# A change to a kernel

A Trainium2 kernel in Tile. Each change is traced through the code before it is run; then its result is given, and at the end why.

## The inputs

From the reference program:

~~~python
kernel_name = 'mk_decoder_preln_d2_seqx_r4_2c236e'
~~~

The reference program's inputs, by name, type and shape:

~~~text
x: float32 [2, 1024, 256]
ctx_768: float32 [2, 64, 192]
mask_BxS2_bk0: bool [2, 64]
L0_attn_ln1_g: float32 [256]
L0_attn_ln1_b: float32 [256]
L0_attn_wq: float32 [256, 256]
L0_attn_wk: float32 [256, 256]
L0_attn_wv: float32 [256, 256]
L0_attn_wo: float32 [256, 256]
L0_attn_bo: float32 [256]
L0_attn_ln2_g: float32 [256]
L0_attn_ln2_b: float32 [256]
L0_attn_w_ff1: float32 [256, 1024]
L0_attn_b_ff1: float32 [1024]
L0_attn_w_ff2: float32 [1024, 256]
L0_attn_b_ff2: float32 [256]
L0_attn_w_d: float32 [256, 256]
L0_attn_b_d: float32 [256]
L0_xattn_ln_x_g: float32 [192]
L0_xattn_ln_x_b: float32 [192]
L0_xattn_ln_l_g: float32 [256]
L0_xattn_ln_l_b: float32 [256]
L0_xattn_qn_g: float32 [64]
L0_xattn_kn_g: float32 [64]
L0_xattn_Wq: float32 [256, 256]
L0_xattn_Wkv: float32 [512, 192]
L0_xattn_Wlkv: float32 [512, 256]
L0_xattn_Wo: float32 [256, 256]
L0_xattn_bo: float32 [256]
L0_ffn_wf: float32 [256, 256]
L0_ffn_uf: float32 [256, 256]
L0_ffn_bf: float32 [256]
L0_ffn_wi: float32 [256, 256]
L0_ffn_ui: float32 [256, 256]
L0_ffn_bi: float32 [256]
L0_ffn_wc: float32 [256, 256]
L0_ffn_uc: float32 [256, 256]
L0_ffn_bc: float32 [256]
L0_ffn_wo: float32 [256, 256]
L0_ffn_uo: float32 [256, 256]
L0_ffn_bo: float32 [256]
L0_ffn_in_c: float32 [256]
L1_attn_Wqkv: float32 [16, 256, 48]
L1_attn_bqkv: float32 [16, 48]
L1_attn_Wout: float32 [256, 256]
L1_attn_bout: float32 [256]
L1_xattn_wq: float32 [256, 256]
L1_xattn_bq: float32 [256]
L1_xattn_wk: float32 [192, 256]
L1_xattn_bk: float32 [256]
L1_xattn_wv: float32 [192, 256]
L1_xattn_bv: float32 [256]
L1_xattn_wo: float32 [256, 256]
L1_xattn_bo: float32 [256]
L1_ffn_router_w: float32 [256, 8]
L1_ffn_w0_kernel: float32 [8, 256, 1368]
L1_ffn_w1_kernel: float32 [8, 256, 1368]
L1_ffn_wo_kernel: float32 [8, 1368, 256]
~~~

## The kernel

This version passes the check below. Parts that the changes do not touch are left out, as marked.

~~~python
from contextlib import ExitStack, contextmanager
from itertools import chain, zip_longest
import concourse.bass as bass
import concourse.tile as tile
from concourse import mybir
from concourse.masks import make_identity
from concourse._compat import with_exitstack
F32 = mybir.dt.float32
BF16 = mybir.dt.bfloat16
U8 = mybir.dt.uint8
AF = mybir.ActivationFunctionType
ALU = mybir.AluOpType
AX = mybir.AxisListType
P = 128
B, N, D = 2, 1024, 256
NT = B * N // P
TB = N // P
DC = D // P
CTX, CK, CP = 64, 192, 96
FF = 1024
EPS = 1e-5
NEG = -1e30
G, E, C, SG = 8, 8, 64, 256
HID = 1368
AWAY = 1024
# ... lines 26 to 38 left out
    plan, at = {}, 0
# ... lines 40 to 53 left out
        for name, (at, ch, cols) in plan.items()
    }
def drain(steps):
    for _ in steps:
        pass
class Core:
# ... lines 60 to 71 left out
    def t(self):
        return self.ps.tile([P, 512], F32, tag="t", bufs=self.count["t"], name="ps_t")
    def o(self):
        return self.ps.tile([P, 512], F32, tag="o", bufs=self.count["o"], name="ps_o")
    def small(self, shape, tag, bufs=4):
        return self.tiny.tile(shape, F32, tag=tag, bufs=bufs, name=tag)
    def evac(self, out, in_):
# ... lines 79 to 81 left out
        else:
            self.nc.scalar.copy(out, in_)
    def vec(self, name, i=0, parts=P):
        at = VEC[name][0] + i
        return self.vecs[:parts, at : at + 1]
    def affine(self, out, in_, scale, bias, kc):
        if kc % 2 == 0:
            self.nc.vector.tensor_scalar(out, in_, scale, bias, ALU.mult, ALU.add)
        else:
            self.nc.scalar.activation(out, in_, AF.Identity, bias=bias, scale=scale)
    def rsqrt(self, v, n, parts=P):
        nc = self.nc
        if n <= 8:
            y = self.small([P, n], f"rs_y{n}")
            nc.gpsimd.tensor_tensor(y[:parts], v, self.minus_half[:parts, :n], ALU.pow)
            return y
        sd = self.small([P, n], f"rs_sd{n}")
        y = self.small([P, n], f"rs_y{n}")
        t = self.small([P, n], f"rs_t{n}")
        nc.scalar.activation(sd[:parts], v, AF.Sqrt)
        nc.vector.reciprocal(y[:parts], sd[:parts])
        nc.vector.tensor_mul(t[:parts], y[:parts], y[:parts])
        nc.vector.tensor_mul(t[:parts], t[:parts], v)
        nc.vector.tensor_scalar(t[:parts], t[:parts], -0.5, 1.5, ALU.mult, ALU.add)
        nc.vector.tensor_mul(y[:parts], y[:parts], t[:parts])
        return y
    def ln_stats(self, rows, n, twice=False, parts=P):
        nc = self.nc
        st = self.small([P, n, 6], f"ln_st{n}")
        mv = self.small([P, n, 2], f"ln_mv{n}")
        for i in range(n):
            nc.vector.bn_stats(st[:parts, i, :], rows(i))
        for i in range(n):
            nc.vector.bn_aggr(mv[:parts, i, :], st[:parts, i, :])
        ve = self.small([P, n], f"ln_ve{n}")
        nc.vector.tensor_scalar_add(ve[:parts], mv[:parts, :, 1], EPS)
        r = self.rsqrt(ve[:parts], n, parts)
        if not twice:
            return mv, r
        u = self.small([P, n], f"ln_u{n}")
        nc.vector.tensor_mul(u[:parts], r[:parts], r[:parts])
        nc.vector.tensor_mul(u[:parts], u[:parts], mv[:parts, :, 1])
        nc.vector.tensor_scalar_add(u[:parts], u[:parts], EPS)
        r2 = self.rsqrt(u[:parts], n, parts)
        rr = self.small([P, n], f"ln_rr{n}")
        nc.vector.tensor_mul(rr[:parts], r2[:parts], r[:parts])
        return mv, r, rr
    def ln_apply(self, out, in_, mv, r, i):
        self.nc.vector.tensor_scalar(
            out, in_, mv[:, i, 0:1], r[:, i : i + 1], ALU.subtract, ALU.mult
        )
    def feature_major(self, rows, dst, put=None):
        for kc in range(DC):
            tb = self.t()
            for i in range(4):
                self.nc.tensor.transpose(tb[:, i * P : (i + 1) * P], rows(i)[:, kc * P : (kc + 1) * P], self.ident)
            if put is None:
                self.evac(dst[:, kc, :], tb)
            else:
                put(dst[:, kc, :], tb, kc)
# ... lines 142 to 144 left out
    def add_row(self, four, name):
        self.nc.gpsimd.tensor_tensor(four, four, self.row(name).unsqueeze(1).to_broadcast([P, 4, D]), ALU.add)
# ... lines 147 to 151 left out
def norm_rows(k, pool, x, g, twice=False, bufs=2):
    rows = lambda i: x[:, 4 * g + i, :]
    got = k.ln_stats(rows, 4, twice)
    r = got[-1]
    xh = pool.tile([P, 4, D], F32, tag="xh", bufs=bufs, name="xh")
    for i in range(4):
        k.ln_apply(xh[:, i, :], rows(i), got[0], r, i)
    return xh
class Linear:
# ... lines 161 to 170 left out
    def turned(self, rows, out, put):
        k = self.k
        for kc in range(DC):
            tb = k.t()
            for i in range(4):
                k.nc.tensor.transpose(tb[:, i * P : (i + 1) * P], rows[:, i, kc * P : (kc + 1) * P], k.ident)
            put(out[:, kc, :], tb, kc)
    def norm(self, b, half):
# ... lines 179 to 183 left out
        mv, r, rr = k.ln_stats(rows, 4, twice=True)
        xh = self.rows4("xh").rearrange("p (t d) -> p t d", d=D)
        for i in range(4):
            k.ln_apply(xh[:, i, :], rows(i), mv, rr, i)
        self.turned(
            xh, self.hT[b][:, :, half * 512 : (half + 1) * 512],
            lambda out, in_, kc: k.affine(out, in_, k.vec("ln1_g", kc), k.vec("ln1_b", kc), kc),
        )
        for i in range(4):
            k.ln_apply(self.h0[:, 4 * g + i, :], rows(i), mv, r, i)
    def keys(self, b):
        k, nc, w = self.k, self.k.nc, self.w
        scale = 64.0 ** -0.25
        hT = self.hT[b]
        kT = self.kT[b] = self.long("kT")
        for mc in range(DC):
# ... lines 200 to 209 left out
            m = k.small([P, 1], "k_m")
            nc.vector.tensor_reduce(m, s, AX.X, ALU.max, negate=True)
            nc.vector.tensor_scalar_mul(m, m, scale)
            nc.scalar.activation(
                kT[:, mc, :], s, AF.Exp, bias=m, scale=scale, accum_out=self.ksum[:, b, mc : mc + 1]
            )
        nc.vector.reciprocal(self.ksum[:, b, :], self.ksum[:, b, :])
# ... lines 217 to 230 left out
    def values(self, b):
        vr = self.vr[b] = self.own.tile([P, TB, D], F32, tag="vr", bufs=2, name="vr")
        for g in range(2):
            s = self.rows_of(b, g, "wv")
            self.k.nc.scalar.copy(vr[:, 4 * g : 4 * g + 4, :].rearrange("p t d -> p (t d)"), s)
    def queries(self, b):
        k, nc = self.k, self.k.nc
        scale = 64.0 ** -0.25
        qT = self.qT[b] = self.long("qT")
        for g in range(2):
# ... lines 241 to 243 left out
            m, sm = k.small([P, 16], "q_m"), k.small([P, 16], "q_s")
            nc.vector.tensor_reduce(m, s, AX.X, ALU.max)
            nc.vector.tensor_tensor(q3, s, m.unsqueeze(2).to_broadcast([P, 16, 64]), ALU.subtract)
            nc.scalar.activation(qe, qe, AF.Exp, scale=scale)
            nc.vector.tensor_reduce(sm, q3, AX.X, ALU.add)
            nc.vector.reciprocal(sm, sm)
            nc.vector.tensor_tensor(q3, q3, sm.unsqueeze(2).to_broadcast([P, 16, 64]), ALU.mult)
# ... lines 251 to 254 left out
    def context(self, b):
# ... lines 256 to 258 left out
        for at in range(0, TB, 4):
# ... lines 260 to 270 left out
        for pr in range(DC):
            for i in range(TB):
                nc.tensor.matmul(
                    t[:, pr * P : (pr + 1) * P],
                    lhsT=vr[:, i, pr * P : (pr + 1) * P],
                    rhs=krs[i // 4][:, i % 4, pr * P : (pr + 1) * P],
# ... lines 277 to 279 left out
        for hh in range(2):
            sl = slice(hh * 64, hh * 64 + 64)
            nc.vector.tensor_copy(c[sl, :, sl], t[sl, : DC * P].rearrange("p (r d) -> p r d", r=DC)[:, :, sl])
        t = k.t()
        for pr in range(DC):
            nc.tensor.matmul(
                t[:, pr * D : (pr + 1) * D], lhsT=c[:, pr, :], rhs=w["wo"][:, pr, :], start=True, stop=True
            )
        wc = self.wc[b] = self.own.tile([P, DC, D], F32, tag=f"wc{b}", bufs=1, name=f"wc{b}")
        sums = self.ksum[:, b, :]
        nc.vector.scalar_tensor_tensor(
            wc[:64, 0, :], t[:64, :D], sums[:64, 0:1], k.row("bo")[:64], ALU.mult, ALU.add
        )
        nc.vector.tensor_scalar_mul(wc[64:, 0, :], t[64:, :D], sums[64:, 0:1])
        nc.vector.tensor_scalar_mul(wc[:, 1, :], t[:, D:], sums[:, 1:2])
    def attend(self, b):
        k, nc = self.k, self.k.nc
        for g in range(2):
            s = k.s()
            for i in range(4):
                at = (4 * g + i) * P
                for pr in range(DC):
                    nc.tensor.matmul(
                        s[:, i * D : (i + 1) * D],
                        lhsT=self.qT[b][:, pr, at : at + P],
                        rhs=self.wc[b][:, pr, :],
                        start=(pr == 0),
                        stop=(pr == DC - 1),
# ... lines 308 to 310 left out
    def front(self, g):
# ... lines 312 to 314 left out
        mv, r = k.ln_stats(rows, 4)
        xh = self.four("xh").rearrange("p (t d) -> p t d", d=D)
        for i in range(4):
            k.ln_apply(xh[:, i, :], rows(i), mv, r, i)
        hT = self.ffT[g] = self.four("hT2").rearrange("p (c n) -> p c n", c=DC)
        self.turned(
            xh, hT, lambda out, in_, kc: k.affine(out, in_, k.vec("ln2_g", kc), k.vec("ln2_b", kc), kc)
        )
    def back(self, g):
# ... lines 324 to 337 left out
        for f2 in range(4):
            fT = self.pool.tile([P, 2, 512], F32, tag="fT", bufs=4, name="fT")
            for i in range(2):
                tb = k.t()
                fc = 2 * f2 + i
                for kc in range(DC):
                    nc.tensor.matmul(
                        tb,
# ... lines 346 to 350 left out
                nc.scalar.activation(fT[:, i, :], tb, AF.Gelu_apprx_tanh, bias=k.vec("b_ff1", fc))
# ... lines 352 to 365 left out
        oT = self.four("oT").rearrange("p (c n) -> p c n", c=DC)
        for dc in range(DC):
            nc.scalar.activation(
                oT[:, dc, :], out[:, dc * 512 : (dc + 1) * 512], AF.Identity, bias=k.vec("b_ff2", dc)
# ... lines 370 to 372 left out
        nc.vector.tensor_tensor(four, four, k.row("b_d").unsqueeze(1).to_broadcast([P, 4, D]), ALU.add)
        s = k.f()
        for i in range(4):
            for c in range(DC):
                nc.tensor.matmul(
                    s[:, i * D : (i + 1) * D],
                    lhsT=oT[:, c, i * P : (i + 1) * P],
# ... lines 380 to 385 left out
    def attention(self, own):
# ... lines 387 to 408 left out
        drain(self.back(0))
        self.attend(1)
    def rest(self):
        drain(self.back(1))
        for g in range(2, 4):
            self.front(g)
class Latent:
# ... lines 416 to 418 left out
    def __init__(self, k, x, wt, pool):
# ... lines 420 to 423 left out
        self.pair1 = tile("pair1", [P, P])
        self.pair1h = tile("pair1h", [P, P], BF16)
        self.ones_h = tile("ones_h", [P, P], BF16)
        self.ident_h = tile("ident_h", [P, P], BF16)
        nc.gpsimd.memset(self.pair1, 0.0)
        for hh in range(2):
            sl = slice(hh * 64, hh * 64 + 64)
            nc.gpsimd.memset(self.pair1[sl, sl], 1.0)
        nc.gpsimd.tensor_copy(self.pair1h, self.pair1)
        nc.gpsimd.memset(self.ones_h, 1.0)
        nc.gpsimd.tensor_copy(self.ident_h, k.ident)
        self.parts = []
        for i in range(2):
# ... lines 437 to 447 stand in the diff
        cr = tile("cr", [P, CK])
        nc.sync.dma_start(out=cr, in_=ctx)
        m8 = tile("m8", [P, B * CTX], U8)
        nc.sync.dma_start(out=m8, in_=mask[0].partition_broadcast(P))
        self.mrow = tile("mrow", [P, B, CTX])
        nc.vector.tensor_copy(self.mrow.rearrange("p b n -> p (b n)"), m8)
        nc.vector.tensor_scalar(self.mrow, self.mrow, 1.0, -NEG, ALU.subtract, ALU.mult)
        c8 = tile("c8", [P, B], U8)
        for hh in range(2):
            for b in range(B):
                nc.sync.dma_start(
                    out=c8[hh * 64 : hh * 64 + 64, b : b + 1],
# ... lines 460 to 463 left out
        nc.vector.tensor_scalar(self.mcol, self.mcol, 1.0, -NEG, ALU.subtract, ALU.mult)
# ... lines 465 to 468 left out
        mv, r = k.ln_stats(lambda i: cr, 1)
        nc.vector.tensor_scalar(cr, cr, mv[:, 0, 0:1], r[:, 0:1], ALU.subtract, ALU.mult)
        yield
        tb = k.t()
        for kc in range(2):
            nc.tensor.transpose(tb[:CP, kc * P : (kc + 1) * P], cr[:, kc * CP : (kc + 1) * CP], k.ident)
        xcT = tile("xcT", [CP, 2, B, 2, CTX])
        for kc in range(2):
            for d in range(2):
                k.affine(
                    xcT[:, kc, :, d, :],
                    tb[:CP, kc * P : (kc + 1) * P].rearrange("p (b n) -> p b n", b=B),
# ... lines 481 to 483 left out
        for b in range(B):
            tb = k.t()
            for kc in range(2):
                nc.tensor.matmul(
                    tb,
# ... lines 489 to 494 left out
            sq = pool.tile([P, D], F32, tag="cksq", bufs=2, name="cksq")
            nc.scalar.copy(kt, tb[:, :D])
            for hh in range(2):
                sl = slice(hh * 64, hh * 64 + 64)
                nc.vector.tensor_copy(
                    self.vbd[sl, b, :, hh, :],
                    tb[sl, D:].rearrange("p (r h d) -> p r h d", h=2, d=64)[:, :, hh, :],
                )
            yield
            nc.vector.tensor_mul(sq, kt, kt)
            ss = k.small([P, 4], "ss4")
            nc.vector.tensor_reduce(ss, sq.rearrange("p (h d) -> p h d", d=64), AX.X, ALU.add)
            nc.vector.tensor_scalar(ss, ss, 1.0 / 64, 1e-16, ALU.mult, ALU.max)
            ri = k.rsqrt(ss, 4)
            k3 = kt.rearrange("p (h d) -> p h d", d=64)
            nc.vector.tensor_tensor(k3, k3, ri.unsqueeze(2).to_broadcast([P, 4, 64]), ALU.mult)
            tb = k.t()
            for pr in range(2):
                nc.tensor.transpose(tb[:, pr * P : (pr + 1) * P], kt[:, pr * P : (pr + 1) * P], k.ident)
            for hh in range(2):
                sl = slice(hh * 64, hh * 64 + 64)
                nc.vector.tensor_scalar_mul(
                    self.kbd[sl, b, :, hh, :],
                    tb[sl, : 2 * P].rearrange("p (r d n) -> p r d n", r=2, d=2)[:, :, hh, :],
                    self.gk[sl],
                )
            yield
# ... lines 522 to 529 stand in the diff
                for i in range(4):
                    at = (kc * 4 + i) * P
                    nc.tensor.transpose(s[:, at : at + P], xh[:, i, kc * P : (kc + 1) * P], k.ident)
            for kc in range(DC):
                k.affine(
# ... lines 535 to 543 stand in the diff
                for kc in range(DC):
                    nc.tensor.matmul(
                        s[:, i * 512 : (i + 1) * 512],
                        lhsT=lnT[:, kc, (t + i) * P : (t + i + 1) * P],
                        rhs=w["qk"][:, kc, :],
                        start=(kc == 0),
                        stop=(kc == DC - 1),
                    )
# ... lines 552 to 559 stand in the diff
        vr = self.vr[b] = keep.tile([P, TB, D], F32, tag="vr", bufs=1, name="vr")
        for t in range(0, TB, 4):
            s = k.s()
            for i in range(4):
                for kc in range(DC):
                    nc.tensor.matmul(
                        s[:, i * D : (i + 1) * D],
                        lhsT=lnT[:, kc, (t + i) * P : (t + i + 1) * P],
                        rhs=w["v"][:, kc, :],
                        start=(kc == 0),
                        stop=(kc == DC - 1),
# ... lines 571 to 578 stand in the diff
                q3, q3, ri[:, t * 8 : (t + 4) * 8].unsqueeze(2).to_broadcast([P, 32, 64]), ALU.mult
            )
            yield
        for pr in range(2):
            u = 2 * b + pr
            for tiles, name, at, g in ((self.q, "qT", 0, self.gq), (self.kt, "kT", D, self.gk)):
                dst = tiles[u] = keep.tile([P, N], F32, tag=name, bufs=2, name=name)
                s = k.s()
                for t in range(TB):
                    nc.tensor.transpose(
                        s[:, t * P : (t + 1) * P], qk[:, t, at + pr * P : at + (pr + 1) * P], k.ident
                    )
                nc.scalar.activation(dst, s, AF.Copy, scale=g)
                if pr:
# ... lines 593 to 595 left out
    def maxima(self, u):
        k, nc, pool = self.k, self.k.nc, self.late
        b, pr = divmod(u, 2)
        q, kt = self.q[u], self.kt[u]
        part = pool.tile([P, 3, TB, 2], F32, tag="part", bufs=2, name="part")
        for j in range(2):
            s = k.s()
            for i in range(4):
                nc.tensor.matmul(
                    s[:, i * P : (i + 1) * P],
                    lhsT=q[:, (4 * j + i) * P : (4 * j + i + 1) * P],
                    rhs=self.kbd[:, b, pr].rearrange("p h n -> p (h n)"),
                    start=(i == 0),
                    stop=(i == 3),
                    skip_group_check=True,
                )
            s3 = s[:, :512].rearrange("p (g n) -> p g n", n=CTX)
            nc.vector.tensor_tensor(
                s3, s3, self.mrow[:, b].unsqueeze(1).to_broadcast([P, 8, CTX]), ALU.add
            )
            nc.vector.tensor_reduce(
                part[:, 2, 4 * j : 4 * j + 4, :].rearrange("p t h -> p (t h)"), s3, AX.X, ALU.max, negate=True
            )
            yield
        for qt in range(TB):
            for half in range(2):
                s = k.s()
                s3 = s.rearrange("p (h n) -> p h n", h=2)
                for hh in range(2):
                    rows = slice(hh * 64, hh * 64 + 64)
# ... lines 626 to 632 left out
                nc.vector.tensor_reduce(part[:, half, qt, :], s3, AX.X, ALU.max, negate=True)
                yield
        m = pool.tile([P, TB, 2], F32, tag="m", bufs=2, name="m")
        nc.vector.tensor_tensor(m, part[:, 0], part[:, 1], ALU.min)
        nc.vector.tensor_tensor(m, m, part[:, 2], ALU.min)
# ... lines 638 to 642 left out
    def augment(self, u):
        k, nc, pool = self.k, self.k.nc, self.late
        tb = k.t().bitcast(BF16)
        mp = self.parts[u % 2].rearrange("p t h c -> p t (h c)")
        for t in range(TB):
            nc.tensor.transpose(tb[:, t * P : (t + 1) * P], mp[:, t, :], self.ident_h)
        rows = self.rows[u] = pool.tile([P, N], BF16, tag="mrows", bufs=2, name="mrows")
        nc.vector.tensor_copy(rows, tb)
    def product(self):
        k, nc, pool = self.k, self.k.nc, self.late
        u, j, kk, first, last, pT, acc = self.waiting.pop(0)
        b, pr = divmod(u, 2)
        if first:
            self.o = k.o()
        if kk < TB:
            for hh in range(2):
                h = 2 * pr + hh
                nc.tensor.matmul(
                    self.o[hh * 64 : hh * 64 + 64, :],
                    lhsT=self.vr[b][:, kk, h * 64 : (h + 1) * 64],
                    rhs=pT[:, hh, :],
                    start=first,
                    stop=last,
                    skip_group_check=True,
                )
        else:
            nc.tensor.matmul(
                self.o, lhsT=self.vbd[:, b, pr].rearrange("p h d -> p (h d)"), rhs=pT[:, 0, :],
                start=first, stop=last, skip_group_check=True,
            )
            self.text_pT = pT
# ... lines 674 to 690 stand in the diff
        q, kt, rows = self.q[u], self.kt[u], self.rows[u]
        for j in range(2):
            cols = slice(j * 512, (j + 1) * 512)
            acc = pool.tile([P, 2, 512], F32, tag="acc", bufs=2, name="acc")
            for n, kk in enumerate([TB] + list(range(TB))):
                s = k.s()
                pT = pool.tile([P, 2, 512], F32, tag="pT", bufs=5, name="pT")
                if kk == TB:
                    nc.tensor.matmul(
                        s[:, :512], lhsT=self.kbd[:, b, pr].rearrange("p h n -> p (h n)"), rhs=q[:, cols],
                        start=True, stop=False,
                    )
                    nc.tensor.matmul(s[:, :512], lhsT=self.pair1h, rhs=rows[:, cols], start=False, stop=True)
                    nc.scalar.activation(pT[:, 0, :], s[:, :512], AF.Exp, bias=self.mcol[:, b : b + 1])
                else:
                    s3 = s.rearrange("p (h n) -> p h n", h=2)
                    for i in range(2):
                        for hh in range(2):
                            hr = slice(hh * 64, hh * 64 + 64)
                            nc.tensor.matmul(
                                s3[:, hh, :],
                                lhsT=self.ones_h[hr, :] if i else kt[hr, kk * P : (kk + 1) * P],
                                rhs=rows[hr, cols] if i else q[hr, cols],
                                start=(i == 0),
                                stop=(i == 1),
                            )
                    nc.scalar.activation(pT, s3, AF.Exp)
                    if n == 1:
                        before = pT
# ... lines 720 to 725 stand in the diff
                yield
    def finish(self, b):
        k, nc, x = self.k, self.k.nc, self.x
        for j in range(2):
            s = k.s()
            for i in range(4):
                for c in range(DC):
                    nc.tensor.matmul(
                        s[:, i * D : (i + 1) * D],
                        lhsT=self.oT[(b, j)][:, c, i * P : (i + 1) * P],
                        rhs=self.w["wo"][:, c, :],
                        start=(c == 0),
                        stop=(c == DC - 1),
                    )
            four = x[:, b * TB + 4 * j : b * TB + 4 * j + 4, :]
            nc.vector.tensor_tensor(four, four, s.rearrange("p (t d) -> p t d", t=4), ALU.add)
            yield
    def start(self, ctx, mask):
        text, prepare = self.text(ctx, mask), self.prepare(0)
        next(text)
# ... lines 746 to 748 left out
    def run(self, late):
        def drain(steps):
            for _ in steps:
                pass
        self.late, self.oT = late, {}
# ... lines 754 to 756 left out
        def max_step():
# ... lines 758 to 763 left out
            next(ahead)
            made += 1
            if i == n - 1:
                drain(ahead)
# ... lines 768 to 775 left out
        for u in range(units):
# ... lines 777 to 779 left out
            for i in range(n):
                if u == 2 and i == 4:
                    side = self.finish(0)
                if u != 0 or i < n - self.LEAD:
                    max_step()
                next(attend)
                next(side, None)
                if u + 1 < units and i == n - self.LEAD + 2:
                    self.augment(u + 1)
            drain(attend)
            if u == 0:
                drain(side)
                for _ in range(self.LEAD):
                    max_step()
# ... lines 794 to 800 stand in the diff
    xT = pool.tile([P, DC, B * N], F32, tag="xT", bufs=1, name="xT")
    for g in range(NT // 4):
        xh = norm_rows(k, pool, x, g)
        k.feature_major(lambda i: xh[:, i, :], xT[:, :, g * 512 : (g + 1) * 512])
    gb = pool.tile([P, 3, DC], F32, tag="gb", bufs=1, name="gb")
    for gi, (u, bias) in enumerate((("uf", "bf"), ("ui", "bi"), ("uc", "bc"))):
        for mc in range(DC):
            o = k.t()
            for kc in range(DC):
                nc.tensor.matmul(
                    o[:, 0:1],
                    lhsT=w[u][:, kc, mc * P : (mc + 1) * P],
# ... lines 813 to 816 left out
            nc.vector.tensor_add(gb[:, gi, mc : mc + 1], o[:, 0:1], k.vec(bias, mc))
    state = None
    for step in range(2):
        new = pool.tile([P, DC, N], F32, tag="state", bufs=2, name="state")
        for nb in range(2):
            cols = slice(nb * 512, (nb + 1) * 512)
            for mc in range(DC):
                gates = []
                for gi, (wn, un, bias) in enumerate((("wf", "uf", "bf"), ("wi", "ui", "bi"), ("wc", "uc", "bc"))):
# ... lines 826 to 838 left out
                    nc.scalar.activation(
                        gt, o, AF.Tanh if gi == 2 else AF.Sigmoid,
                        bias=k.vec(bias, mc) if step else gb[:, gi, mc : mc + 1],
# ... lines 842 to 849 left out
                else:
                    nc.vector.scalar_tensor_tensor(
                        new[:, mc, cols], f, k.vec("in_c", mc), i, ALU.mult, ALU.add
# ... lines 853 to 856 left out
        for t in range(NT):
            rows = slice((t % TB) * P, (t % TB + 1) * P)
# ... lines 859 to 870 left out
class Causal:
# ... lines 872 to 880 left out
        at = VEC["sq_b"][0]
# ... lines 882 to 892 left out
    def prepare(self, b):
# ... lines 894 to 898 left out
        for g in range(2):
            xh = norm_rows(k, pool, x, 2 * b + g, bufs=1)
# ... lines 901 to 903 left out
            for kc in range(DC):
                for i in range(4):
                    at = (kc * 4 + i) * P
                    nc.tensor.transpose(s[:, at : at + P], xh[:, i, kc * P : (kc + 1) * P], k.ident)
            nc.scalar.copy(xT[:, :, g * 512 : (g + 1) * 512], s.rearrange("p (c n) -> p c n", c=DC))
            yield
        for t in range(0, TB, 4):
# ... lines 911 to 920 left out
            nc.vector.tensor_tensor(
                vr[:, t : t + 4, :, :16],
                s.rearrange("p (t h d) -> p t h d", t=4, d=16),
                self.bv.rearrange("p (h d) -> p h d", d=16).unsqueeze(1).to_broadcast([P, 4, 16, 16]),
                ALU.add,
            )
            yield
    def project(self, u):
        k, nc, pool = self.k, self.k.nc, self.pool
        b, grp = divmod(u, 4)
        for name, tiles, bias, scale in (
            ("k", self.kt, k.vec("sk_b", grp), 1.0),
            ("q", self.q, self.qb[:, grp : grp + 1], 0.25),
        ):
# ... lines 935 to 945 left out
            nc.scalar.activation(dst, s, AF.Identity, bias=bias, scale=scale)
            yield
    def plan(self):
        b = []
        for j in range(2):
            for kk in list(range(4 * j, 4 * j + 4)) + list(range(4 * j)):
                b += [(j, kk, pr, max(0, kk * P - j * 512)) for pr in (1, 0)]
        left = [(qt, half, pr) for qt in range(TB) for half in range(qt // 4 + 1) for pr in range(2)]
        wide = lambda qt, half: min(512, (qt + 1) * P - half * 512)
        a = [None] * len(b)
        for i, (_, _, pr, q0) in enumerate(b):
            at = (i + self.LEAD) % len(b)
            pick = next(
                e for e in left if wide(*e[:2]) == 512 - q0 and e[2] != pr and (e[0] < 4) == (at < 8)
# ... lines 960 to 963 left out
    def maxima(self, u):
        k, nc, pool = self.k, self.k.nc, self.pool
        q, kt, m = self.q[u], self.kt[u], self.mneg[u % 2]
        part = pool.tile([P, 2, 4, 4], F32, tag="part", bufs=2, name="part")
        for qt, half, pr, n in self.a:
# ... lines 969 to 971 left out
            for hh in range(2):
                rows = slice((2 * pr + hh) * 32, (2 * pr + hh) * 32 + 32)
# ... lines 974 to 980 left out
            if at + n == (qt + 1) * P:
                nc.vector.tensor_tensor(
                    s3[:, :, n - P : n],
                    s3[:, :, n - P : n],
                    k.causal.unsqueeze(1).to_broadcast([P, 2, P]),
                    ALU.add,
                )
            two = slice(2 * pr, 2 * pr + 2)
            out = m[:, qt, two, AUG] if qt < 4 else part[:, half, qt - 4, two]
            nc.vector.tensor_reduce(out, s3[:, :, :n], AX.X, ALU.max, negate=True)
            yield
        nc.vector.tensor_tensor(m[:, 4:, :, AUG], part[:, 0], part[:, 1], ALU.min)
    def augment(self, u, half):
# ... lines 994 to 999 left out
        nc.vector.tensor_tensor(q, q, s[:, :512], ALU.add)
    def product(self):
# ... lines 1002 to 1006 left out
        cols = slice(q0, 512) if first else slice(mid, 512) if self.half else slice(q0, mid)
        for hh in range(4):
            nc.tensor.matmul(
# ... lines 1010 to 1014 left out
                skip_group_check=True,
# ... lines 1016 to 1020 left out
        if last:
            nc.scalar.copy(oS[:, grp, j * 512 : (j + 1) * 512], self.o)
    def attend(self, u):
# ... lines 1024 to 1029 left out
        for j, kk, pr, q0 in self.b:
            if pr:
                pts = {}
            pT = pts[pr] = self.late.tile([P, 2, 512], F32, tag="pT", bufs=7, name="pT")
            heads = []
            for hh in range(2):
                rows = slice((2 * pr + hh) * 32, (2 * pr + hh) * 32 + 32)
# ... lines 1037 to 1047 left out
            if kk >= 4 * j:
                nc.gpsimd.affine_select(
                    out=pT[:, :, q0 : q0 + P], in_=pT[:, :, q0 : q0 + P], compare_op=ALU.is_ge,
                    fill=0.0, base=0, pattern=[[0, 2], [1, P]], channel_multiplier=-1,
# ... lines 1052 to 1054 left out
            if pr == 0:
# ... lines 1056 to 1058 left out
    def finish(self, b):
        k, nc, pool, x = self.k, self.k.nc, self.pool, self.x
        oS = self.oS[b]
        for t in range(0, TB, 2):
            s = k.s()
            for i in range(2):
                for grp in range(4):
                    at = i * 512 + grp * P
                    nc.tensor.transpose(s[:, at : at + P], oS[:, grp, (t + i) * P : (t + i + 1) * P], k.ident)
            s3 = s.rearrange("p (t h d) -> p t h d", t=2, d=32)
            rd = k.small([P, 2, 16], "rd")
            nc.vector.reciprocal(rd, s3[:, :, :, AUG])
            y = self.late.tile([P, 2, D], F32, tag="y", bufs=1, name="y")
            nc.vector.tensor_tensor(
                y.rearrange("p t (h d) -> p t h d", d=16),
                s3[:, :, :, :16],
                rd.unsqueeze(3).to_broadcast([P, 2, 16, 16]),
                ALU.mult,
            )
            yield
            s = k.s()
            for c in range(DC):
                for i in range(2):
                    at = (c * 2 + i) * P
                    nc.tensor.transpose(s[:, at : at + P], y[:, i, c * P : (c + 1) * P], k.ident)
            yT = self.late.tile([P, DC, 2 * P], F32, tag="yT", bufs=2, name="yT")
            nc.scalar.copy(yT.rearrange("p c n -> p (c n)"), s[:, :512])
            yield
            for i in range(2):
                for c in range(DC):
                    nc.tensor.matmul(
                        s[:, 512 + i * D : 512 + (i + 1) * D],
                        lhsT=yT[:, c, i * P : (i + 1) * P],
                        rhs=self.w["wo"][:, c, :],
                        start=(c == 0),
                        stop=(c == DC - 1),
                    )
            two = x[:, b * TB + t : b * TB + t + 2, :]
            nc.vector.tensor_tensor(two, two, s[:, 512:].rearrange("p (t d) -> p t d", t=2), ALU.add)
            yield
# ... lines 1099 to 1101 left out
    def run(self, late):
        self.late = late
        def drain(steps):
            for _ in steps:
                pass
# ... lines 1107 to 1109 left out
        def max_step():
# ... lines 1111 to 1116 left out
            next(ahead)
            made += 1
            if i == n - 1:
                drain(ahead)
# ... lines 1121 to 1124 left out
        for u in range(units):
# ... lines 1126 to 1129 left out
            for i in range(n):
                if u == 4 and i == 4:
                    side = self.finish(0)
# ... lines 1133 to 1135 left out
                next(attend)
                if i in (10, 14):
                    next(project, None)
                if i % 3 == 2:
                    next(side, None)
# ... lines 1141 to 1144 left out
            drain(attend)
            drain(project)
            if u <= 1:
                drain(side)
        while self.waiting:
            self.product()
        drain(side)
        drain(self.finish(1))
class Cross:
    def __init__(self, k, x, wt, pool):
# ... lines 1155 to 1160 left out
        for base, step, mult in ((0, -16, 1), (15, 16, -1)):
            nc.gpsimd.affine_select(
                out=self.own, in_=self.own, compare_op=ALU.is_ge, fill=0.0, base=base,
                pattern=[[step, 8], [0, CTX]], channel_multiplier=mult,
# ... lines 1165 to 1169 left out
        self.to_heads = tile("to_heads", [P, 8, 32])
        nc.gpsimd.memset(self.to_heads, 0.0)
        flat = self.to_heads.rearrange("p j n -> p (j n)")
        for hh in range(2):
            for at in (hh, hh + 16):
                nc.gpsimd.memset(flat[hh * 64 : hh * 64 + 64, at : at + 239 : 34], 1.0)
        self.to_rows = tile("to_rows", [P, DC, 8, 16])
        nc.gpsimd.memset(self.to_rows, 1.0)
        for q in range(4):
            part = self.to_rows[q * 32 : q * 32 + 32]
            for sign in (1, -1):
                nc.gpsimd.affine_select(
                    out=part, in_=part, compare_op=ALU.is_ge, fill=0.0, base=0,
                    pattern=[[-8 * sign, DC], [-sign, 8], [0, 16]], channel_multiplier=sign,
                )
        self.parts = []
        for hh in range(2):
# ... lines 1187 to 1190 left out
        at = VEC["xq_b"][0]
        nc.vector.tensor_scalar_mul(self.qb, k.vecs[:, at : at + 2], 0.25)
        self.q, self.xh = {}, {}
    def text(self, ctxT):
# ... lines 1195 to 1209 left out
        for b in range(B):
# ... lines 1211 to 1228 left out
            for c in range(DC):
                nc.vector.scalar_tensor_tensor(
                    self.keys[:, b, c],
                    s[:, c * CTX : (c + 1) * CTX].unsqueeze(1).to_broadcast([P, 8, CTX]),
                    k.vec("xk_b", c), self.own, ALU.add, ALU.mult,
                )
            for hh in range(2):
                rows = slice(hh * 64, hh * 64 + 64)
                of = lambda t: t.rearrange("p (c g h d) -> p c g h d", c=DC, h=2, d=16)[:, :, :, hh, :]
                nc.vector.tensor_tensor(
                    self.values[rows, b, :, :, hh, :], of(s[rows, 512 : 512 + D]), of(bv[rows]), ALU.add
                )
            yield
    def norm(self, u):
        k, nc, pool = self.k, self.k.nc, self.pool
        four = self.x[:, 4 * u : 4 * u + 4, :]
        st = k.small([P, 4, 6], "st", 2)
        mv = k.small([P, 4, 2], "mv", 2)
        ve = k.small([P, 4], "ve", 2)
        for i in range(4):
            nc.vector.bn_stats(st[:, i, :], four[:, i, :])
            if i % 2:
                yield
        for i in range(4):
            nc.vector.bn_aggr(mv[:, i, :], st[:, i, :])
        nc.vector.tensor_scalar_add(ve, mv[:, :, 1], EPS)
        r = k.rsqrt(ve, 4)
        yield
        xh = self.xh[u] = pool.tile([P, 4, D], F32, tag="xh", bufs=2, name="xh")
        for i in range(4):
            k.ln_apply(xh[:, i, :], four[:, i, :], mv, r, i)
# ... lines 1260 to 1263 left out
    def front(self, u):
        k, nc, pool = self.k, self.k.nc, self.pool
        b = u // 2
        xh = self.xh.pop(u)
        s = k.s()
        for kc in range(DC):
            for i in range(4):
                at = (kc * 4 + i) * P
                nc.tensor.transpose(s[:, at : at + P], xh[:, i, kc * P : (kc + 1) * P], k.ident)
        xT = pool.tile([P, DC, 512], F32, tag="xT", bufs=2, name="xT")
        nc.scalar.copy(xT, s.rearrange("p (c n) -> p c n", c=DC))
# ... lines 1275 to 1286 left out
        nc.vector.tensor_scalar(q[:, 0, :], s[:, :512], k.vec("xq_b", 0), 0.25, ALU.add, ALU.mult)
        nc.scalar.activation(q[:, 1, :], s[:, 512:], AF.Identity, bias=self.qb[:, 1:2], scale=0.25)
        yield
        m = pool.tile([P, 4, 16], F32, tag="m", bufs=2, name="m")
        for i in range(4):
# ... lines 1292 to 1300 left out
            nc.vector.tensor_reduce(
                m[:, i, :], s.rearrange("p (h n) -> p h n", n=CTX), AX.X, ALU.max, negate=True
            )
            if i == 3:
                mp = self.parts[u % 2]
                for part in range(3):
                    nc.vector.tensor_copy(mp[:, :, :, part], m)
                    if part < 2:
                        nc.vector.tensor_tensor(m, m, mp[:, :, :, part], ALU.subtract)
            yield
    def back(self, u):
# ... lines 1312 to 1314 left out
        tb = k.t().bitcast(BF16)
        mp = self.parts[u % 2].rearrange("p t h d -> p t (h d)")
        for c in range(DC):
            for i in range(4):
                at = (c * 4 + i) * P
                nc.tensor.transpose(tb[:, at : at + P], mp[:, i, c * P : (c + 1) * P], self.ident_h)
        rows = pool.tile([P, DC, 512], BF16, tag="mrows", bufs=2, name="mrows")
        nc.vector.tensor_copy(rows.rearrange("p c n -> p (c n)"), tb)
        yield
        pTs = []
        for c in range(DC):
            pair = [k.s(), k.s()]
            for i in range(2):
                for g in range(4):
                    gr = slice(g * 32, g * 32 + 32)
# ... lines 1330 to 1342 left out
        s, sums = k.s(), k.t()
# ... lines 1344 to 1353 left out
        nc.scalar.copy(os.rearrange("p c n -> p (c n)"), s)
        yield
        for c in range(DC):
            for g in range(4):
                for t in range(4):
                    nc.tensor.matmul(
                        sums[t * 32 : t * 32 + 32, :P],
                        lhsT=self.to_heads[:, 4 * c + g, :],
# ... lines 1362 to 1365 left out
        rs = pool.tile([P, P], F32, tag="rs", bufs=2, name="rs")
        nc.vector.reciprocal(rs, sums[:, :P])
# ... lines 1368 to 1370 left out
        for c in range(DC):
            for t in range(4):
                tr = slice(t * 32, t * 32 + 32)
                at = t % 2 * 512 + c * P
                nc.tensor.matmul(
                    pair[t // 2][:, at : at + P],
                    lhsT=self.to_rows[tr, c].rearrange("p h d -> p (h d)"),
                    rhs=rs[tr, :],
# ... lines 1379 to 1381 left out
        for i in range(2):
            of = lambda v: v[:, :, i * D : (i + 1) * D].rearrange("p c (t n) -> p c t n", n=P)
            nc.vector.tensor_tensor(
                of(yT), of(os), pair[i].rearrange("p (t m n) -> p m t n", t=2, n=P)[:, :DC], ALU.mult
# ... lines 1386 to 1398 left out
        nc.vector.tensor_tensor(four, four, s.rearrange("p (t d) -> p t d", t=4), ALU.add)
        yield
    def run(self, ctxT, moe):
        def drain(steps):
            for _ in steps:
                pass
# ... lines 1405 to 1408 left out
        next(text)
        drain(self.norm(0))
        drain(text)
        front = self.front(0)
        next(front)
        next(front)
        drain(self.norm(1))
        drain(front)
        before = iter(())
        for u in range(units):
# ... lines 1419 to 1422 left out
            for step in order if u else order.replace("r", ""):
                next({"b": back, "f": front, "n": norm, "o": before, "r": route, "c": choose}[step], None)
            for steps in (front, norm):
                drain(steps)
            before = back
        drain(before)
        drain(route)
        drain(choose)
# ... lines 1431 to 1434 left out
class Experts:
    def __init__(self, k, pool, x, xn, w0, w1, wo, router):
# ... lines 1437 to 1445 left out
        self.rank, self.base = tile("rank", [P, TB, E]), tile("base", [P, TB, E])
        nc.gpsimd.iota(self.rank, pattern=[[0, TB], [-1, E]], base=E, channel_multiplier=0,
                       allow_small_or_imprecise_dtypes=True)
        nc.gpsimd.iota(self.base, pattern=[[0, TB], [C, E]], base=AWAY, channel_multiplier=0,
                       allow_small_or_imprecise_dtypes=True)
        self.iota = [tile(f"iota{i}", [P, E * C]) for i in range(2)]
        nc.gpsimd.iota(self.iota[0], pattern=[[1, E * C]], base=AWAY, channel_multiplier=0,
                       allow_small_or_imprecise_dtypes=True)
        nc.gpsimd.iota(self.iota[1].rearrange("p (q h c) -> p q h c", h=2, c=C),
                       pattern=[[2 * C, E // 2], [-C, 2], [1, C]], base=AWAY + C, channel_multiplier=0,
# ... lines 1456 to 1476 left out
    def scores(self, u, pool):
        k, nc = self.k, self.k.nc
        four = self.x[:, 4 * u : 4 * u + 4, :]
        st = pool.tile([P, 4, 6], F32, tag="r_st", bufs=1, name="r_st")
        mv = pool.tile([P, 4, 2], F32, tag="r_mv", bufs=1, name="r_mv")
        ve = pool.tile([P, 4], F32, tag="r_ve", bufs=1, name="r_ve")
        for i in range(4):
            nc.vector.bn_stats(st[:, i, :], four[:, i, :])
            if i == 1:
                yield
        for i in range(4):
            nc.vector.bn_aggr(mv[:, i, :], st[:, i, :])
        nc.vector.tensor_scalar_add(ve, mv[:, :, 1], EPS)
        yield
        r = k.rsqrt(ve, 4)
        yield
        for i in range(4):
            k.ln_apply(self.xn[:, 4 * u + i, :], four[:, i, :], mv, r, i)
# ... lines 1495 to 1501 left out
        nc.scalar.copy(xT, s.rearrange("p (c n) -> p c n", c=DC))
# ... lines 1503 to 1513 left out
        nc.scalar.copy(self.lg[:, 4 * u : 4 * u + 4, :].rearrange("p t e -> p (t e)"), t[:, : 4 * E])
        yield
    def choose(self, b, pool):
        k, nc = self.k, self.k.nc
        mine = slice(b * TB, (b + 1) * TB)
# ... lines 1519 to 1522 left out
        bc = lambda v: v.unsqueeze(2).to_broadcast([P, TB, E])
        d, e, tmp, m1, m2 = r("d"), r("e"), r("tmp"), r("m1"), r("m2")
        mx, sm = r1("mx"), r1("sm")
        nc.vector.tensor_reduce(mx, lg, AX.X, ALU.max)
        nc.vector.tensor_tensor(d, lg, bc(mx), ALU.subtract)
        nc.scalar.activation(e, d, AF.Exp)
        nc.vector.scalar_tensor_tensor(tmp, d, 0.0, self.rank, ALU.is_equal, ALU.mult)
        nc.vector.tensor_reduce(sm, tmp, AX.X, ALU.max)
# ... lines 1531 to 1533 left out
        def before(mask):
            tb = k.t()
            out = tb[:, : TB * E].rearrange("p (g h e) -> p h g e", h=2, e=E)
            nc.tensor.matmul(out[:, 0], lhsT=k.strict, rhs=flat(mask)[:, 0], start=True, stop=True)
            nc.tensor.matmul(out[:, 1], lhsT=k.strict, rhs=flat(mask)[:, 1], start=True, stop=False)
            nc.tensor.matmul(out[:, 1], lhsT=k.ones, rhs=flat(mask)[:, 0], start=False, stop=True)
            return tb, tb[:, : TB * E].rearrange("p (t e) -> p t e", e=E)
        tb, out1 = before(m1)
        tot = tb[:, TB * E : TB * E + 4 * E].rearrange("p (g e) -> p g e", e=E)
        nc.tensor.matmul(tot, lhsT=k.ones, rhs=flat(m1)[:, 0], start=True, stop=False)
        nc.tensor.matmul(tot, lhsT=k.ones, rhs=flat(m1)[:, 1], start=False, stop=True)
        rest = d
        nc.vector.scalar_tensor_tensor(rest, m1, 0.0, e, ALU.is_equal, ALU.mult)
        nc.vector.tensor_reduce(gates[1], rest, AX.X, ALU.max)
        nc.vector.tensor_tensor(tmp, rest, bc(gates[1]), ALU.is_equal)
        nc.vector.tensor_mul(tmp, tmp, self.rank)
        nc.vector.tensor_reduce(sm, tmp, AX.X, ALU.max)
# ... lines 1551 to 1554 left out
        def place(out, m, slot):
            nc.vector.scalar_tensor_tensor(m, out, float(C), m, ALU.is_lt, ALU.mult)
# ... lines 1557 to 1577 left out
    def combine(self, cp, cT, t):
# ... lines 1579 to 1586 left out
        tb = k.t()
# ... lines 1588 to 1593 left out
    def run_in(self, pool, out, held):
# ... lines 1595 to 1623 left out
        with tc.tile_pool(name="moe_hid", bufs=1) as hp:
            for e in range(E):
# ... lines 1626 to 1644 left out
                for sp in range(2):
                    o = k.o()
                    for i in range(2):
                        st = 2 * sp + i
# ... lines 1649 to 1684 left out
def decoder_kernel(ctx: ExitStack, tc: tile.TileContext, a, out):
    nc = tc.nc
    const = ctx.enter_context(tc.tile_pool(name="const", bufs=1))
# ... lines 1688 to 1698 left out
    k.ones = const.tile([P, P], F32, tag="ones", name="ones")
    nc.gpsimd.memset(k.ones, 1.0)
    k.ones_row = k.ones[0:1, :]
    k.minus_half = const.tile([P, 8], F32, tag="minus_half", name="minus_half")
# ... lines 1703 to 1782 left out
    for name, (at, ch, cols) in plan.items():
# ... lines 1784 to 1794 left out
def _arrays(i):
    import numpy as np
    i = {n: np.asarray(v) for n, v in i.items()}
    A, X, R, S, Y, M = "L0_attn_", "L0_xattn_", "L0_ffn_", "L1_attn_", "L1_xattn_", "L1_ffn_"
    wqkv = i[S + "Wqkv"].transpose(1, 0, 2)
    bqkv = i[S + "bqkv"]
    sq, sk, sv = (wqkv[:, :, n * 16 : n * 16 + 16].reshape(D, D) for n in range(3))
# ... lines 1802 to 1811 left out
    for n, (at, cols) in VEC.items():
        v = vec[n].reshape(cols, -1).T
        vecs[: v.shape[0], at : at + cols] = v
    row = {
        "bo": i[A + "bo"], "b_d": i[A + "b_d"], "xa_bo": i[X + "bo"],
        "cell_bo": i[R + "bo"], "bout": i[S + "bout"], "xb_bo": i[Y + "bo"], "sv_b": bv, "xv_b": i[Y + "bv"],
    }
# ... lines 1819 to 1859 left out
~~~

## The check

Each version is built for the chip and then run in the instruction-level simulator with its race detector on. The run must end, and the outputs must be finite and agree with the reference within bounds. A version can fail by a data race, a semaphore race, a deadlock, NaN or inf, wrong values, a read of memory that it has not written, or a refusal by the build. The simulator fills memory that was never written with NaN and refuses most reads of bytes that still belong to an earlier tile. Tile gives a tile its slot at its first write; tiles of one tag take their slots in the order in which the code first writes them, while other ready work may be reordered; a deadlock over slots is found when the kernel is built. The race detector takes semaphore waits and drains, with what follows from them, as order. Queue order serves between TensorE's matmuls and transposes, except in the row-tile case below; on another engine it does not order a compute instruction's write after an earlier compute instruction's read, whatever the distance. It also counts as data races, when nothing orders them, two engines on one PSUM bank and 32-partition quadrant, reads included; two matmuls from different row tiles of one tiling mode into one bank and quadrant; and two Pool instructions in which different Q7 cores both read or both write the same 16 partitions, the cores being counted from each operand's start partition. A wait on an engine's compute instruction covers its earlier compute instructions. Most reads of SBUF or PSUM bytes last written under another tensor's name are refused, padding included.

## Change 1, to the kernel above

~~~diff
--- before.py
+++ after.py
@@ -437,11 +437,24 @@
             m = tile(f"mparts{i}", [P, TB, 2, 64], BF16)
             nc.gpsimd.memset(m, 0.0)
             self.parts.append(m)
+        self.to_heads = tile("to_heads", [P, 48])
+        nc.gpsimd.memset(self.to_heads, 0.0)
+        nc.gpsimd.memset(self.to_heads[:, 16:32], 1.0)
+        self.to_rows = tile("to_rows", [P, 2, 64])
+        nc.gpsimd.memset(self.to_rows, 1.0)
+        for q in range(4):
+            part = self.to_rows[q * 32 : q * 32 + 32]
+            for sign in (1, -1):
+                nc.gpsimd.affine_select(
+                    out=part, in_=part, compare_op=ALU.is_ge, fill=0.0, base=0,
+                    pattern=[[-16 * sign, 2], [0, 64]], channel_multiplier=sign,
+                )
         self.gk = k.vec("kn_g")
         self.gq = tile("gq", [P, 1])
         nc.vector.tensor_scalar_mul(self.gq, k.vec("qn_g"), 0.125)
         self.q, self.kt, self.vr, self.rows = {}, {}, {}, {}
         self.waiting = []
+        self.undivided = None
     def text(self, ctx, mask):
         k, nc, pool, w = self.k, self.k.nc, self.pool, self.w
         tile = lambda name, shape, dt=F32: pool.tile(shape, dt, tag=name, bufs=1, name=name)
@@ -522,8 +535,31 @@
     def prepare(self, b):
         k, nc, pool, x, w = self.k, self.k.nc, self.pool, self.x, self.w
         lnT = pool.tile([P, DC, N], F32, tag="lnT", bufs=1, name="lnT")
+        st, mv = k.small([P, TB, 6], "pr_st", 1), k.small([P, TB, 2], "pr_mv", 1)
+        u, rr, nm = (k.small([P, TB], f"pr_{n}", 1) for n in ("u", "rr", "nm"))
+        for i in range(TB):
+            nc.vector.bn_stats(st[:, i, :], x[:, 8 * b + i, :])
+            if i == 3:
+                yield
+        for i in range(TB):
+            nc.vector.bn_aggr(mv[:, i, :], st[:, i, :])
+        nc.vector.tensor_scalar_add(u, mv[:, :, 1], EPS)
+        r = k.rsqrt(u, TB)
+        yield
+        nc.vector.tensor_mul(u, r, r)
+        nc.vector.tensor_mul(u, u, mv[:, :, 1])
+        nc.vector.tensor_scalar_add(u, u, EPS)
+        r2 = k.rsqrt(u, TB)
+        yield
+        nc.vector.tensor_mul(rr, r2, r)
+        nc.vector.scalar_tensor_tensor(nm, mv[:, :, 0], -1.0, rr, ALU.mult, ALU.mult)
         for g in range(2):
-            xh = norm_rows(k, pool, x, 2 * b + g, twice=True, bufs=1)
+            xh = pool.tile([P, 4, D], F32, tag="xh", bufs=1, name="xh")
+            for i in range(4):
+                j = 4 * g + i
+                nc.scalar.activation(
+                    xh[:, i, :], x[:, 8 * b + j, :], AF.Identity, bias=nm[:, j : j + 1], scale=rr[:, j : j + 1]
+                )
             yield
             s = k.s()
             for kc in range(DC):
@@ -535,9 +571,10 @@
                     lnT[:, kc, g * 512 : (g + 1) * 512], s[:, kc * 512 : (kc + 1) * 512],
                     k.vec("ln_l_g", kc), k.vec("ln_l_b", kc), kc,
                 )
-            yield
+        yield
         qk = pool.tile([P, TB, 512], F32, tag="qk", bufs=1, name="qk")
-        ss = pool.tile([P, TB * 8], F32, tag="ss", bufs=2, name="ss")
+        ss = pool.tile([P, TB * 8], F32, tag="ss", bufs=1, name="ss")
+        ri = pool.tile([P, TB * 8], F32, tag="ri", bufs=1, name="ri")
         for t in range(0, TB, 2):
             s = k.s()
             for i in range(2):
@@ -552,8 +589,11 @@
             sq = pool.tile([P, 1024], F32, tag="sq", bufs=1, name="sq")
             nc.scalar.activation(sq, s, AF.Square)
             nc.scalar.copy(qk[:, t : t + 2, :].rearrange("p t n -> p (t n)"), s)
-            nc.vector.tensor_reduce(
-                ss[:, t * 8 : (t + 2) * 8], sq.rearrange("p (h d) -> p h d", d=64), AX.X, ALU.add
+            two = ss[:, t * 8 : (t + 2) * 8]
+            nc.vector.tensor_reduce(two, sq.rearrange("p (h d) -> p h d", d=64), AX.X, ALU.add)
+            nc.vector.tensor_scalar(two, two, 1.0 / 64, 1e-16, ALU.mult, ALU.max)
+            nc.gpsimd.tensor_tensor(
+                ri[:, t * 8 : (t + 2) * 8], two, k.minus_half[:, 0:1].to_broadcast([P, 16]), ALU.pow
             )
             yield
         keep = self.late if b else pool
@@ -571,8 +611,6 @@
                     )
             nc.scalar.copy(vr[:, t : t + 4, :].rearrange("p t d -> p (t d)"), s)
             yield
-        nc.vector.tensor_scalar(ss, ss, 1.0 / 64, 1e-16, ALU.mult, ALU.max)
-        ri = k.rsqrt(ss, TB * 8)
         for t in range(0, TB, 4):
             q3 = qk[:, t : t + 4, :].rearrange("p t (h d) -> p (t h) d", d=64)
             nc.vector.tensor_tensor(
@@ -674,17 +712,36 @@
         if not last:
             return
         sums = k.t()
-        nc.tensor.matmul(sums, lhsT=self.pair1, rhs=self.text_pT[:, 0, :], start=True, stop=False, skip_group_check=True)
-        for hh in range(2):
-            nc.tensor.matmul(
-                sums[hh * 64 : hh * 64 + 64, :], lhsT=k.ones[:, :64], rhs=acc[:, hh, :],
-                start=False, stop=True, skip_group_check=True,
-            )
+        for i in range(3):
+            lhsT = (self.pair1[:, 48:80], self.to_heads[:, 16:48], self.to_heads[:, 0:32])[i]
+            rhs = (self.text_pT[:, 0, :], acc[:, 0, :], acc[:, 1, :])[i]
+            for t in range(4):
+                nc.tensor.matmul(
+                    sums[t * 32 : t * 32 + 32, :P], lhsT=lhsT, rhs=rhs[:, t * P : (t + 1) * P],
+                    start=(i == 0), stop=(i == 2),
+                )
         if pr == 0:
             self.oT[(b, j)] = pool.tile([P, 2, 512], F32, tag=f"oT{j}", bufs=1, name=f"oT{j}")
-        rs = pool.tile([P, 512], F32, tag="rs", bufs=2, name="rs")
-        nc.vector.reciprocal(rs, sums)
-        nc.vector.tensor_tensor(self.oT[(b, j)][:, pr, :], self.o, rs, ALU.mult)
+        out = self.oT[(b, j)][:, pr, :]
+        nc.scalar.copy(out, self.o)
+        rs = pool.tile([P, P], F32, tag="rs", bufs=2, name="rs")
+        nc.vector.reciprocal(rs, sums[:, :P])
+        self.undivided = (out, rs)
+    def divide(self):
+        if self.undivided is None:
+            return
+        k, nc = self.k, self.k.nc
+        out, rs = self.undivided
+        self.undivided = None
+        tb = k.t()
+        for t in range(4):
+            tr = slice(t * 32, t * 32 + 32)
+            nc.tensor.matmul(
+                tb[:, t * P : (t + 1) * P],
+                lhsT=self.to_rows[tr].rearrange("p h d -> p (h d)"), rhs=rs[tr, :],
+                start=True, stop=True,
+            )
+        nc.vector.tensor_tensor(out, out, tb, ALU.mult)
     def attend(self, u):
         k, nc, pool = self.k, self.k.nc, self.late
         b, pr = divmod(u, 2)
@@ -720,6 +777,7 @@
                     else:
                         add = nc.gpsimd if n % 2 else nc.vector
                         add.tensor_tensor(acc, before if n == 2 else acc, pT, ALU.add)
+                self.divide()
                 self.waiting.append((u, j, kk, n == 0, n == TB, pT, acc))
                 if len(self.waiting) > self.LAG:
                     self.product()
@@ -794,7 +852,10 @@
         while self.waiting:
             self.product()
         drain(side)
-        drain(self.finish(1))
+        finish = self.finish(1)
+        next(finish)
+        self.divide()
+        drain(finish)
 def recurrent_cell(k, x, wt, pool):
     nc = k.nc
     w = views(wt, W_CELL)
~~~

### Trace

1. The hunks, in order.
- `__init__`: new SBUF tiles `to_heads` [128, 48] and `to_rows` [128, 2, 64], written on GpSimd; new state `self.undivided`.
- `prepare`, norm: `norm_rows` is replaced by statistics over 8 row blocks (tags `pr_st`, `pr_mv`, `pr_u`, `pr_rr`, `pr_nm`, and `rs_y8` through `k.rsqrt(u, TB)`); `xh` is now written by ScalarE.
- `prepare`: the second `yield` leaves the `g` loop; `ss` goes to bufs=1; new tag `ri`.
- `prepare`: scale, clamp and `pow` are done per 16 columns inside the `qk` loop.
- `prepare`: the whole-tile clamp and `k.rsqrt(ss, TB * 8)` are removed.
- `product`: sums go to `sums[t*32:t*32+32, :P]` (PSUM tag "t"); ScalarE copies `self.o` into `oT`; `rs` shrinks to [128, 128]; new `divide` with four matmuls into one `k.t()` tile.
- `attend`: calls `self.divide()` before each append.
- `run`: one step of `finish(1)`, then `divide`, then the rest.

2. Constants. `to_heads` is 1 on columns 16..31 only. So `to_heads[:, 16:48]` gives output columns 0..15 one and 16..31 zero, and `to_heads[:, 0:32]` the reverse. `pair1[:, 48:80]`: columns 48..63 are 1 on partitions 0..63, columns 64..79 on partitions 64..127. Rows 0..15 of each quadrant therefore collect head 0, rows 16..31 head 1.
For `to_rows`, with p counted from the slice start as in the `Cross` lines of the same form: sign 1 keeps p − 16h ≥ 0, sign −1 keeps 16h − p ≥ 0, so p = 16h. Row 0 selects head 0, row 16 head 1. Both tiles are fully memset before any read.

3. Do the GpSimd writes trip the Q7 rule? `memset(self.to_rows, 1.0)` starts at partition 0; `affine_select` on `part` starts at 32, 64, 96, so counted from the operand start, cores 0 and 1 write partitions that cores 2..7 wrote in the memset. Both access the same tile, write then read-write, so Tile records a dependency and places the wait. The four `part` slices are disjoint from each other. The memset-to-select dependency closes it for the memset and the selects.

4. Norm arithmetic. `u = var + EPS`, `r = u^-0.5`, then `u = r*r*var + EPS`, `r2`, `rr = r2*r`: the same as `ln_stats(twice=True)`. `nm = -mean*rr`, and the activation gives `x*rr + nm = (x - mean)*rr`. Rows `8*b + j`, j = 0..7, equal `4*(2b+g) + i`. `rsqrt` with n = 8 takes the GpSimd branch and reads `minus_half[:, :8]`; that tile is [128, 8]. `r` and `r2` share tag `rs_y8` with bufs=4, two live at once. Scale and bias as [128, 1] fp32 pointers are legal for ScalarE.

5. `ri`. Trips t = 0, 2, 4, 6 write columns 0:16, 16:32, 32:48, 48:64; the reads are 0:32 and 32:64, all after the loop. Operands of the `pow` are SBUF only. Is bufs=1 a slot deadlock between `prepare(0)` and `prepare(1)`? The last readers of `ss` and `ri` for b = 0 lie inside `prepare(0)` and need nothing from b = 1. The driver lines 746 to 748 that step the generators are left out, so the changed `yield` count cannot be tested.

6. The `sums` matmuls. For i = 0, t = 0..3 each has `start=True` into partitions 0:32, 32:64, 64:96, 96:128 of one bank. Does a later start clear an open group? The Trainium skill, "PSUM — Partial Sum Buffer", states that the clear covers the bank only on the quadrants written, so groups in different quadrants are independent. All operands span 128 partitions from 0, so there is one row tile and four column tiles. i = 1, 2 accumulate. `reciprocal(rs, sums[:, :P])` reads only written columns, all 32 rows positive sums. Clean.

7. `divide`, by hand. `tb = k.t()` is [128, 512] fp32, 2048 bytes per partition, one bank.
- t = 0: `lhsT=to_rows[0:32]`, `rhs=rs[0:32]`, out `tb[:, 0:128]`
- t = 1: operands at partition 32, out `tb[:, 128:256]`
- t = 2: partition 64, `tb[:, 256:384]`
- t = 3: partition 96, `tb[:, 384:512]`
K = 32, M = 128. The Trainium skill, "TensorE: Matmul & The Clock Gate", takes the row tile from the operands' start partition, so these are four row tiles of one tiling mode. Each writes all four quadrants of the same bank.
Does anything order them? The columns are disjoint, so no data dependency exists between them; each waits only on `rs`, `to_rows` and the slot of `tb`. They are issued back to back on TensorE with no other engine between. Tile gives two TensorE instructions queue order only, and the check excludes queue order across row tiles. The Trainium skill, "PSUM — Partial Sum Buffer", says different row tiles cannot access one bank at once and software must synchronise them. Matmuls t = 0 and t = 1 are thus a counted race on bank and quadrant. The values would otherwise be right: output partition (h, d), column t*128+n gets `rs[32t + 16h, n]`.
It is first reached in `attend` at the first step after the first `product` with `last` true, that is unit 0, j = 0.

8. ScalarE copy of `self.o` and later VectorE multiply of `out`. `self.o` is now read by ScalarE alone, after the matmuls, in the same tile, so Tile orders it. `out *= tb` follows the copy as a read-after-write on `oT`. One PSUM input only, which VectorE allows.

9. Can `self.undivided` be overwritten before use? Last products are 9 steps apart and `divide` runs every step inside `attend`. In the final `while self.waiting` loop, only (u=3, j=1) has `last` among the remaining entries unless `LAG` reaches 9; `LAG` is left out. With `pT` bufs=5 it is small. The tail: `next(finish)` reads `oT[(1,0)]`, already divided in `attend(3)`; `divide` then handles `oT[(1,1)][:, 1, :]` before j = 1 reads it. `finish(0)` begins at u = 2, i = 4; the product ending unit 1 comes `LAG` steps into unit 2 and its division one step later. With `LAG` ≤ 4 the j = 1 read at i = 5 follows a division at i ≤ 4 or, at `LAG` = 4, within `next(attend)` ahead of `next(side)`. This holds on the printed lines.

10. Weighing. Space growth is under 1.5 KiB per partition, offset by `rs` shrinking, and no printed operand is illegal. The faults in steps 5 and 9 are only unseen possibilities. The race of step 7 is structural: four row tiles into the single bank of `tb`, on every schedule, at the first `divide`. The build is expected to succeed and the race detector to report that PSUM bank conflict first.

Verdict before the run: it fails with a data race (chance of passing: 7 in 100).

### Result

The version failed with a data race.

~~~text
PsumBankConflict: PSUM bank conflict (core 0): PE WRITE(ps_t_1774) and the earlier PE WRITE(ps_t_1774) both use PSUM bank 6, partitions 0-31, and nothing orders them: the earlier instruction is PE instruction #786 and engine PE is only synchronized with PE instructions through #769. PSUM collision: two Tensor Engine matmuls from different row tiles (stationary operands at SBUF partitions 0 and 32, tiling mode 32x128) write the same PSUM bank quadrant (partitions 0-127 and 0-127) without ordering. The PE array runs different row tiles of one tiling mode concurrently; on trn2 this is NRT error 1004 (PSUM_COLLISION) at 4 or more fp32 columns per matmul and silently wrong sums at 1-2 columns.
Prior Instruction I-1775 :  PE Matmult wait:S[DVE_49]>=345 out=[dt.float32@ps_t_1774_set:[[512, 128], [1, 128]]] in=[dt.float32@rs_1749_set:[[128, 32], [1, 128]], dt.float32@to_rows_785_set:[[128, 32], [1, 128]]] start_tensor_calc=True stop_tensor_calc=True tile_size=(32, 128) tile_position=(0, 0) 
Current Instruction I-1776 :  PE Matmult out=[dt.float32@ps_t_1774_set+128:[[512, 128], [1, 128]]] in=[dt.float32@rs_1749_set+4096:[[128, 32], [1, 128]], dt.float32@to_rows_785_set+4096:[[128, 32], [1, 128]]] start_tensor_calc=True stop_tensor_calc=True tile_size=(32, 128) tile_position=(32, 0) 
~~~

## Trying a fix

Step 7 already found this fault: `rs_1749` and `to_rows_785` at partitions 0 and 32 give tile positions (0, 0) and (32, 0), both writing `ps_t_1774` in bank 6. The repair must use one row tile, so a 128-partition selector replaces the 32-partition slices and needs no more PSUM.

~~~diff
--- before.py
+++ after.py
@@ -441,13 +441,11 @@
         nc.gpsimd.memset(self.to_heads, 0.0)
         nc.gpsimd.memset(self.to_heads[:, 16:32], 1.0)
-        self.to_rows = tile("to_rows", [P, 2, 64])
+        self.to_rows = tile("to_rows", [P, 4, 2, 64])
         nc.gpsimd.memset(self.to_rows, 1.0)
-        for q in range(4):
-            part = self.to_rows[q * 32 : q * 32 + 32]
-            for sign in (1, -1):
-                nc.gpsimd.affine_select(
-                    out=part, in_=part, compare_op=ALU.is_ge, fill=0.0, base=0,
-                    pattern=[[-16 * sign, 2], [0, 64]], channel_multiplier=sign,
-                )
+        for sign in (1, -1):
+            nc.gpsimd.affine_select(
+                out=self.to_rows, in_=self.to_rows, compare_op=ALU.is_ge, fill=0.0, base=0,
+                pattern=[[-32 * sign, 4], [-16 * sign, 2], [0, 64]], channel_multiplier=sign,
+            )
         self.gk = k.vec("kn_g")
         self.gq = tile("gq", [P, 1])
@@ -736,8 +734,7 @@
         tb = k.t()
         for t in range(4):
-            tr = slice(t * 32, t * 32 + 32)
             nc.tensor.matmul(
                 tb[:, t * P : (t + 1) * P],
-                lhsT=self.to_rows[tr].rearrange("p h d -> p (h d)"), rhs=rs[tr, :],
+                lhsT=self.to_rows[:, t].rearrange("p h d -> p (h d)"), rhs=rs,
                 start=True, stop=True,
             )
~~~

The selector is 1 only at p = 32t + 16h, so each K = 128 matmul still picks `rs[32t + 16h, n]`, while zeros cancel the other finite reciprocals. All four matmuls share one row tile, where queue order serves. `to_rows` grows from 512 to 2048 bytes per partition; `rs` had given back 3072 in its pool. Remaining risks are that space and an ordering fault hidden behind the first, both resting partly on left-out lines. Chance of passing: 85 in 100.

The patched version passed the check.

The run confirms the patched version in the simulator; it was not run on a chip. The patch cures the fault: the matmuls of `divide` now form one row tile, with no wait added. One row tile was not the only possible repair, as "must" had it: a PSUM bank for each row tile, or a wait between the matmuls, would also keep them apart. It gives up the 32-row contractions and 1536 more bytes per partition for `to_rows`, keeping the rest of the change. The forecast's doubt about space and a hidden ordering fault, which rested partly on left-out lines, did not come true.

## Why change 1 failed

The Trainium skill, "PSUM — Partial Sum Buffer", decides it: different row tiles cannot use one bank at once, and software must order them. Before the change, `self.pair1` and `k.ones[:, :64]` spanned all 128 partitions, one row tile. `Cross.back` slices its operands, but `pair[t // 2]` and `t % 2 * 512` give each row tile a bank. A chip would be harmed: that page reports error 1004 at 4 or more fp32 columns; these write 128.

The trace in hindsight. Step 7 decided it, with the right cause and pair.

Step 9 has two slips. "at `LAG` = 4, within `next(attend)`" puts the division at i = 5; the product falls at i = `LAG` − 1 and the division at i = `LAG` = 4. "unless `LAG` reaches 9": the j = 0 `last` entry, index 8 of 18, stays for the final loop only from `LAG` = 10; 9 is where its division is lost.

Step 5 rested on left-out driver lines, step 9 on the unprinted `LAG`. The patched version keeps the lines that both steps weighed and passed, so neither doubt is a fault in the simulator. No second fault showed.

To carry over. When new matmuls slice `lhsT` and `rhs` at different start partitions, check whether their outputs share a PSUM bank and quadrant; disjoint columns and queue order do not order different row tiles of one tiling mode. When copying such a pattern, check how the original assigns its banks.
